# A change to a kernel

A Trainium2 kernel in raw Bass. Each change is traced through the code before it is run; then its result is given, and at the end why.

## The inputs

From the reference program:

~~~python
kernel_name = 'mk_sandwich_d1_jaxref_r2_a587f1'
~~~

The reference program's inputs, by name, type and shape:

~~~text
L0_attn_x: float32 [2, 8192, 512]
L0_attn_W_alpha_w: float32 [512, 512]
L0_attn_W_alpha_b: float32 [512]
L0_attn_W_B_w: float32 [512, 512]
L0_attn_W_B_b: float32 [512]
L0_attn_W_C_w: float32 [512, 512]
L0_attn_W_C_b: float32 [512]
L0_attn_D_param: float32 [512]
L0_attn_ln_w: float32 [512]
L0_attn_ln_b: float32 [512]
L0_ffn_weight: float32 [512, 512]
~~~

## The kernel

This version passes the check below. Parts that the changes do not touch are left out, as marked.

~~~python
from contextlib import ExitStack
import numpy as np
import concourse.bass as bass
from concourse import mybir
ALU = mybir.AluOpType
ACT = mybir.ActivationFunctionType
F32 = mybir.dt.float32
F16 = mybir.dt.float16
AX_X = mybir.AxisListType.X
RMAX = bass.bass_isa.ReduceOp.max
P = 128
EPS = 1e-5
ROUND = 1.5 * 2.0 ** 23
TINY = 1e-30
W_TOP = 2.0 ** 14
N_SCALE = 2.0 ** 11
Z_SCALE = 2.0 ** 10
H_TOP = 2.0 ** 15
LAG_N = 1
LAG_T1 = 2
LAG_D = 4
LAG_AU = 5
LAG_SPLIT = 6
LAG_Y = 9
LAG_Z = 10
LAG_Q = 11
LAG_F = 12
ROUND_BEATS = 16
def gated_scan_ternary_block(nc, x, Wa, ba, WB, bB, WC, bC, D, lw, lb, FW, ident, signs, out):
    B, T, DM = x.shape
    C = DM // P
    G = 4
    TILES = B * T // P
    GT = G * P
    assert B == 2 and C == 4 and DM == 512 and T % (2 * GT) == 0 and C == G
    assert TILES % ROUND_BEATS == 0
    SQ = float(np.sqrt(DM))
    HAD = float(np.float32(1.0 / np.sqrt(DM)))
    XS, DXS, OS, SS = ROUND_BEATS, 8, 4, 16
    with ExitStack() as ctx:
        def sb(name, shape, dt=F32):
            return ctx.enter_context(nc.sbuf_tensor(name, shape, dt))
        def bank(name):
            return ctx.enter_context(nc.psum_tensor(name, [P, DM], F32))
        def sem(name):
            return ctx.enter_context(nc.semaphore(name))
        WaT = sb("WaT", [P, 2, C, DM], F16)
        WBT = sb("WBT", [P, 2, C, DM], F16)
        WCT = sb("WCT", [P, 2, C, DM], F16)
# ... lines 50 to 52 left out
        I128 = sb("I128", [P, P])
# ... lines 54 to 98 left out
        qi = sb("qi", [P, SS, 1])
        Wa_raw, WB_raw = hf[:, 0, :, :], hf[:, 1, :, :]
        Wa_l, WB_l = xt[:, XS - 2 * C:XS - C, :], xt[:, XS - C:XS, :]
        WC_raw = sb("WC_raw", [P, C, DM])
        FW_raw = sb("FW_raw", [P, C, DM])
        WC_s = WB_l
        lwb = ob[:, 0, :]
        lbb = ob[:, 1, :]
        junk = ob[:, 3, :]
        cols = sb("cols", [P, 24, C])
        (ba_c, bB_c, baw, bBw, bap, bBp, rmA, rmB, wiA, wiB, saA, saB, ssq, nrm, ab, sig, isig,
         su, bu, asum, sc, hp, hn, swc) = [cols[:, n, :] for n in range(24)]
        one = sb("one", [P, 8])
        top, gtop, ginv, Gp = [one[:, n:n + 1] for n in range(4)]
        TA, TB, AL, UU, YY, XH, FF, TS = [bank(n) for n in ("TA", "TB", "AL", "UU", "YY", "XH", "FF", "TS")]
        turns = (TS, FF)
        TQ = TS[:, 0:DM // 2].bitcast(F16)
        x_loaded = [sem(f"x_loaded{n}") for n in range(XS)]
        stored = [sem(f"stored{n}") for n in range(OS)]
        wa_loaded = [sem(f"wa_loaded{j}") for j in range(C)]
        wb_loaded = [sem(f"wb_loaded{j}") for j in range(C)]
        (lw_loaded, ident_loaded, row_loaded, d_loaded, wc_loaded, fw_loaded, memset_done,
         prep_v, wl_done, w_scaled, w_turned, w_hi, w_lo, wlb_done, sums_done, norms_done, top_done, wc_hi,
         bnx_done, aggx_done, tx_done, powx_done, nbx_done, r1_done, er_done, gr_done, n1_done,
         T1_done, hi1_done, lo1_done, AL_done, U_done, sig_done, uev_done, scan_done,
         hhi_done, hlo_done, dx_done, db_done, Y_done, yev_done, bny_done, aggy_done, ty_done, powfy_done,
         x1_done, bnz_done, cy_done, aggz_done, tz_done, powz_done, nbz_done, z_done,
         bf1_done, bf2_done, T2_done, hi2_done, lo2_done, XH_done, amax_done, step_done,
         recip_done, q_done, q16_done, T3_done, qT_done, F_done, fev_done, bnf_done, aggf_done, tf_done,
         nbf_done, fin_done, final_done) = [sem(n) for n in (
            "lw_loaded", "ident_loaded", "row_loaded", "d_loaded", "wc_loaded", "fw_loaded", "memset_done",
            "prep_v", "wl_done", "w_scaled", "w_turned", "w_hi", "w_lo", "wlb_done", "sums_done", "norms_done", "top_done", "wc_hi",
            "bnx_done", "aggx_done", "tx_done", "powx_done", "nbx_done", "r1_done", "er_done", "gr_done", "n1_done",
            "T1_done", "hi1_done", "lo1_done", "AL_done", "U_done", "sig_done", "uev_done", "scan_done",
# ... lines 133 to 136 left out
            "nbf_done", "fin_done", "final_done")]
        def wait(eng, s, count):
            if not isinstance(count, int) or count > 0:
                eng.wait_ge(s, count)
        def live(k0, tile):
            return not isinstance(k0, int) or 0 <= k0 + tile < TILES
        def steps_at(steps, k0, s):
            if isinstance(k0, int) and k0 == 0 and s in steps:
                for part in steps[s]:
                    part()
        def beats(eng, beat, last=LAG_F + 1):
            for s in range(ROUND_BEATS):
                beat(0, s)
            with eng.Fori(ROUND_BEATS, TILES - ROUND_BEATS + 1, ROUND_BEATS) as k0:
                for s in range(ROUND_BEATS):
                    beat(k0, s)
            for s in range(last):
                beat(TILES, s)
        def rows(k0, n):
            half = n // (2 * G)
            return (n // G) % 2, k0 * (P // 2) + half * GT + (n % G) * P
        block = ctx.enter_context(nc.Block())
        SUMS_A, SQUARES, SUMS_B, MAGNITUDES = C, 2 * C, 3 * C, 4 * C
        ready = {}
        @block.vector
        def _(dve):
            count = [0]
            def step(ins):
                count[0] += 1
                ins.then_inc(prep_v, 1)
                dve.wait_ge(prep_v, count[0])
            def top_of_rows(first, W_l, rm, blocks):
                for j in blocks:
                    dve.wait_ge(wl_done, first + j + 1)
                    step(nc.vector.tensor_reduce(rm[:, j:j + 1], W_l[:, j, :], AX_X, ALU.max,
                                                 apply_absolute_value=True))
            def row_scales(rm, wi, sa, name):
                step(nc.vector.tensor_scalar(rm, rm, TINY, None, ALU.max))
                step(nc.vector.reciprocal(wi, rm))
                step(nc.vector.tensor_scalar(wi, wi, W_TOP, None, ALU.mult))
                ready[name] = count[0]
                step(nc.vector.tensor_scalar(sa, rm, 1.0 / W_TOP, 1.0 / N_SCALE, ALU.mult, ALU.mult))
            def whole_bias(sums, badd, b_in, b_out, name):
                dve.wait_ge(row_loaded, 3 * 16)
                dve.wait_ge(sums_done, sums)
                step(nc.vector.tensor_tensor(b_out, badd, b_in, ALU.add))
                ready[name] = count[0]
            def low_parts(first, WT):
                for j in range(C):
                    dve.wait_ge(w_hi, first + j + 1)
                    nc.vector.tensor_tensor(WT[:, 1, :, j * P:(j + 1) * P],
                                            turns[j % 2][:, :].rearrange("p (c n) -> p c n", c=C),
                                            WT[:, 0, :, j * P:(j + 1) * P], ALU.subtract).then_inc(w_lo, 1)
            def state_scales():
                step(nc.vector.tensor_scalar(ab, bBp, -1.0, None, ALU.mult))
                step(nc.vector.tensor_tensor(ab, ab, bBp, ALU.max))
                dve.wait_ge(norms_done, 1)
                step(nc.vector.tensor_tensor(nrm, nrm, rmB, ALU.mult))
                step(nc.vector.scalar_tensor_tensor(out=sig, in0=nrm, scalar=SQ * 1.001, in1=ab,
                                                    op0=ALU.mult, op1=ALU.add))
                step(nc.vector.tensor_scalar(sig, sig, T / H_TOP, TINY, ALU.mult, ALU.max))
                ready["sig"] = count[0]
                step(nc.vector.reciprocal(isig, sig))
                step(nc.vector.tensor_tensor(su, saB, isig, ALU.mult))
                step(nc.vector.tensor_tensor(bu, bBp, isig, ALU.mult))
                ready["su"] = count[0]
            def wc_scale():
                dve.wait_ge(w_hi, 3 * C)
                step(nc.vector.tensor_reduce(top, WC_s.rearrange("p c d -> p (c d)"), AX_X, ALU.max,
                                             apply_absolute_value=True))
                ready["top"] = count[0]
                dve.wait_ge(top_done, 1)
                step(nc.vector.tensor_scalar(gtop, gtop, TINY, None, ALU.max))
                step(nc.vector.reciprocal(ginv, gtop))
                step(nc.vector.tensor_scalar(ginv, ginv, W_TOP, None, ALU.mult))
                step(nc.vector.tensor_scalar(Gp, gtop, 1.0 / W_TOP, None, ALU.mult))
                ready["ginv"] = count[0]
            def wc_low():
                dve.wait_ge(wc_hi, 1)
                step(nc.vector.scalar_tensor_tensor(out=WCT[:, 1, :, :].rearrange("p c d -> p (c d)"),
                                                    in0=WC_s.rearrange("p c d -> p (c d)"), scalar=ginv,
                                                    in1=WCT[:, 0, :, :].rearrange("p c d -> p (c d)"),
                                                    op0=ALU.mult, op1=ALU.subtract))
                ready["WC"] = count[0]
            def tern_scales():
                dve.wait_ge(sums_done, MAGNITUDES)
                step(nc.vector.tensor_scalar(sc, asum, 1.0 / DM, 1e-5, ALU.mult, ALU.max))
                step(nc.vector.tensor_scalar(hp, sc, 0.5, None, ALU.mult))
                step(nc.vector.tensor_scalar(hn, sc, -0.5, None, ALU.mult))
                step(nc.vector.tensor_scalar(swc, sc, HAD / Z_SCALE, None, ALU.mult))
            def tern(j):
                step(nc.vector.tensor_scalar(junk, FW_raw[:, j, :], hn[:, j:j + 1], None, ALU.is_lt))
                step(nc.vector.scalar_tensor_tensor(out=FW_raw[:, j, :], in0=FW_raw[:, j, :], scalar=hp[:, j:j + 1],
                                                    in1=junk, op0=ALU.is_gt, op1=ALU.subtract))
                ready["tern", j] = count[0]
            def diagonal():
                for j in range(C):
                    step(nc.vector.tensor_scalar(swbc[:, j * P:(j + 1) * P], I128[:, :], swc[:, j:j + 1],
                                                 None, ALU.mult))
                ready["diag"] = count[0]
            front = {2: [lambda: top_of_rows(0, Wa_l, rmA, range(C)), lambda: row_scales(rmA, wiA, saA, "A")],
                     3: [lambda: top_of_rows(C, WB_l, rmB, range(2))],
                     4: [lambda: top_of_rows(C, WB_l, rmB, range(2, C)), lambda: row_scales(rmB, wiB, saB, "B")],
                     6: [lambda: whole_bias(SUMS_B, bBw, bB_c, bBp, "bB"), state_scales]}
            during = {3: [lambda: low_parts(0, WaT)],
                      5: [lambda: low_parts(C, WBT), lambda: whole_bias(SUMS_A, baw, ba_c, bap, "ba")],
                      7: [wc_scale], 8: [wc_low],
                      9: [tern_scales, lambda: tern(0)],
                      10: [lambda: tern(1), lambda: tern(2)],
                      11: [lambda: tern(3), diagonal]}
            def low_of_rows(k0, t):
                if live(k0, t):
                    par, i = (t // G) % 2, t % G
                    wait(dve, hi1_done, k0 + t + 1)
                    nc.vector.scalar_tensor_tensor(
                        out=nT[:, par, 1, :, i * P:(i + 1) * P], in0=TA[:, :].rearrange("p (c t) -> p c t", c=C),
                        scalar=N_SCALE, in1=nT[:, par, 0, :, i * P:(i + 1) * P],
                        op0=ALU.mult, op1=ALU.subtract).then_inc(lo1_done, 1)
            def beat(k0, s):
                y, z, p, f, a = s - LAG_Y, s - LAG_Z, s - LAG_Q, s - LAG_F, s - LAG_SPLIT
                m, d = s - LAG_N, s - LAG_D
                filling = isinstance(k0, int) and k0 == 0 and s < LAG_AU
                sx, sm, sy, sz, sp_, sf = s % SS, m % SS, y % SS, z % SS, p % SS, f % SS
                sfy = s % SS
                steps_at(front, k0, s)
                if live(k0, a):
                    par, j = (a // G) % 2, a % G
# ... lines 264 to 267 left out
                    start = hf[:, par, j, GT - 1:GT]
                    if isinstance(k0, int) and k0 + a < 2 * G:
                        start = 0.0
                    else:
                        wait(dve, scan_done, k0 + a - 2 * G + 1)
                    nc.vector.tensor_tensor_scan(hf[:, par, j, :], al[:, a % 2, :], UU[:, :], start,
                                                 ALU.mult, ALU.add).then_inc(scan_done, 1)
                if live(k0, z):
                    wait(dve, powz_done, k0 + z + 1)
# ... lines 277 to 298 left out
                if live(k0, m):
# ... lines 300 to 302 left out
                    nc.vector.tensor_scalar(ve_x[:, sm, 1:2], mv_x[:, sm, 1:2], EPS, None,
                                            ALU.add).then_inc(tx_done, 1)
                steps_at(during, k0, s)
                if live(k0, f):
# ... lines 307 to 310 left out
                if live(k0, y):
# ... lines 312 to 315 left out
                    nc.vector.scalar_tensor_tensor(out=yb[:, y % 2, :], in0=YY[:, :], scalar=gr[:, sy, :],
                                                   in1=dx[:, y % DXS, :], op0=ALU.mult,
                                                   op1=ALU.add).then_inc(yev_done, 1)
                if live(k0, f):
                    nc.vector.bn_aggr(mv_f[:, sf, :], st_f[:, sf, :]).then_inc(aggf_done, 1)
# ... lines 321 to 323 left out
                if live(k0, f):
                    wait(dve, aggf_done, k0 + f + 1)
                    nc.vector.tensor_scalar(ve_fy[:, sfy, 0:1], mv_f[:, sf, 1:2], EPS, None, ALU.add).then_inc(tf_done, 1)
                if live(k0, m):
                    wait(dve, powx_done, k0 + m + 1)
# ... lines 329 to 342 left out
                if live(k0, y):
                    wait(dve, aggy_done, k0 + y + 1)
                    nc.vector.tensor_tensor(ve_fy[:, sfy, 1:2], mv_y[:, sy, 1:2], er[:, sy, :],
                                            ALU.add).then_inc(ty_done, 1)
                if filling:
                    low_of_rows(k0, s - LAG_T1)
                if live(k0, d):
# ... lines 350 to 353 left out
                    nc.vector.scalar_tensor_tensor(out=dx[:, d % DXS, :], in0=bCb[:, :], scalar=r1[:, d % SS, :],
                                                   in1=dx[:, d % DXS, :], op0=ALU.mult,
                                                   op1=ALU.add).then_inc(db_done, 1)
                if live(k0, f):
                    wait(dve, powfy_done, k0 + y + 1)
# ... lines 359 to 364 left out
                if live(k0, z):
                    wait(dve, hi2_done, k0 + z + 1)
                    nc.vector.scalar_tensor_tensor(out=zT[:, z % 2, 1, :], in0=TB[:, :], scalar=Z_SCALE,
                                                   in1=zT[:, z % 2, 0, :], op0=ALU.mult,
                                                   op1=ALU.subtract).then_inc(lo2_done, 1)
                if live(k0, y):
                    wait(dve, powfy_done, k0 + y + 1)
                    nc.vector.scalar_tensor_tensor(out=xt[:, y % XS, :], in0=yb[:, y % 2, :], scalar=rs_fy[:, sfy, 1:2],
                                                   in1=xt[:, y % XS, :], op0=ALU.mult,
                                                   op1=ALU.add).then_inc(x1_done, 1)
                    wait(dve, x1_done, k0 + y + 1)
                    nc.vector.bn_stats(st_z[:, sy, :], xt[:, y % XS, :]).then_inc(bnz_done, 1)
# ... lines 377 to 385 left out
                if live(k0, y):
                    wait(dve, aggz_done, k0 + y + 1)
                    nc.vector.tensor_scalar(ve_z[:, sy, :], mv_z[:, sy, 1:2], EPS, None, ALU.add).then_inc(tz_done, 1)
            beats(dve, beat)
        @block.tensor
        def _(pe):
            def turn(n):
                j = n % C
                if n < 2 * C:
                    pe.wait_ge(w_scaled, n + 1)
                elif n < 3 * C:
                    pe.wait_ge(wc_loaded, 2 * 16)
                else:
                    pe.wait_ge(prep_v, ready["tern", j])
                if n >= 2:
                    pe.wait_ge(w_lo if n - 2 < 2 * C else w_hi, n - 1)
                for c in range(C):
                    if n < 2 * C:
                        src = (Wa_l, WB_l)[n // C][:, j, c * P:(c + 1) * P]
                    elif n < 3 * C:
                        src = WC_raw[:, c, j * P:(j + 1) * P]
                    else:
                        src = FW_raw[:, j, c * P:(c + 1) * P]
                    last = nc.tensor.transpose(turns[n % 2][:, c * P:(c + 1) * P], src, I128[:, :])
                last.then_inc(w_turned, 1)
            def row_turn():
                pe.wait_ge(prep_v, ready["diag"])
                pe.wait_ge(w_hi, 4 * C - 1)
                for j in range(C):
                    last = nc.tensor.matmul(TS[:, j * P:(j + 1) * P], ones[:, :], swbc[:, j * P:(j + 1) * P],
                                            start=True, stop=True)
                last.then_inc(w_turned, 1)
            def turns_of(a, b):
                for n in range(a, b):
                    turn(n)
            def last_turns():
                turns_of(3 * C + 1, 4 * C)
                row_turn()
            pe.wait_ge(ident_loaded, 16)
            pe.wait_ge(memset_done, 4)
            after_T1 = {3: [lambda: turns_of(0, C)], 4: [lambda: turns_of(C, C + 2)], 5: [lambda: turns_of(C + 2, 2 * C)],
                        6: [lambda: turns_of(2 * C, 2 * C + 2)], 7: [lambda: turns_of(2 * C + 2, 3 * C)],
                        9: [lambda: pe.wait_ge(prep_v, ready["WC"])],
                        10: [lambda: turn(3 * C)]}
            after_Y = {11: [last_turns]}
            def project(bk, WT, a, i_par, done):
                for p, (wh, nh) in enumerate(((0, 0), (1, 0), (0, 1))):
                    for c in range(C):
                        last = nc.tensor.matmul(bk[:, :], WT[:, wh, c, (a % G) * P:(a % G + 1) * P],
                                                nT[:, i_par, nh, c, :], start=p == 0 and c == 0,
                                                stop=p == 2 and c == C - 1)
                last.then_inc(done, 1)
            def project_states(k0, n):
                if live(k0, n):
                    par, i = (n // G) % 2, n % G
                    wait(pe, yev_done, k0 + n)
                    for c in range(C):
                        if i == 0:
                            wait(pe, hlo_done, k0 + n + c + 1)
                        for hh, wh in ((0, 0), (0, 1), (1, 0)):
                            last = nc.tensor.matmul(YY[:, :], hT[:, par, hh, c, i * P:(i + 1) * P], WCT[:, wh, c, :],
                                                    start=c == 0 and hh == wh == 0, stop=c == C - 1 and hh == 1)
                    last.then_inc(Y_done, 1)
            def beat(k0, s):
                n = s - LAG_T1
                if live(k0, n):
                    wait(pe, n1_done, k0 + n + 1)
                    wait(pe, lo1_done, k0 + n)
                    for c in range(C):
                        last = nc.tensor.transpose(TA[:, c * P:(c + 1) * P], n1[:, n % 2, c * P:(c + 1) * P], I128[:, :])
                    last.then_inc(T1_done, 1)
                steps_at(after_T1, k0, s)
                n = s - LAG_F
                if live(k0, n):
                    wait(pe, qT_done, k0 + n + 1)
                    wait(pe, fev_done, k0 + n)
                    for c in range(C):
                        last = nc.tensor.matmul(FF[:, :], qT[:, n % 2, c * P:(c + 1) * P], ternT[:, c, :],
                                                start=c == 0, stop=c == C - 1)
                    last.then_inc(F_done, 1)
                draining = isinstance(k0, int) and k0 == TILES and s >= LAG_AU
                if not draining or s == LAG_AU:
                    project_states(k0, s - LAG_Y)
                steps_at(after_Y, k0, s)
                a = s - LAG_AU
                if live(k0, a):
                    if a % G == 0:
                        wait(pe, lo1_done, k0 + a + G)
                    wait(pe, sig_done, k0 + a)
                    project(AL, WaT, a, (a // G) % 2, AL_done)
                n = s - LAG_Q
                if live(k0, n):
                    if isinstance(k0, int) and k0 + n == 0:
                        pe.wait_ge(w_hi, 4 * C + 2)
                    wait(pe, q16_done, k0 + n + 1)
                    wait(pe, qT_done, k0 + n)
                    for c in range(C):
                        last = nc.tensor.transpose(TQ[:, c * P:(c + 1) * P], q16[:, n % 2, c * P:(c + 1) * P], I16[:, :])
                    last.then_inc(T3_done, 1)
                n = s - LAG_Z
                if live(k0, n):
                    wait(pe, bf2_done, k0 + n + 1)
                    wait(pe, lo2_done, k0 + n)
                    for c in range(C):
                        last = nc.tensor.transpose(TB[:, c * P:(c + 1) * P], w2[:, n % 2, c * P:(c + 1) * P], I128[:, :])
                    last.then_inc(T2_done, 1)
                if live(k0, a):
                    wait(pe, scan_done, k0 + a)
                    project(UU, WBT, a, (a // G) % 2, U_done)
                if draining:
                    project_states(k0, s + 1 - LAG_Y)
                if live(k0, n):
                    wait(pe, lo2_done, k0 + n + 1)
                    wait(pe, q_done, k0 + n)
                    for c in range(C):
                        for hl in range(2):
                            last = nc.tensor.matmul(XH[:, c * P:(c + 1) * P], zT[:, n % 2, hl, c * P:(c + 1) * P],
                                                    S128[:, :], start=hl == 0, stop=hl == 1)
                    last.then_inc(XH_done, 1)
            beats(pe, beat)
        @block.scalar
        def _(act):
            def scale_rows(name, W_l, wi):
                act.wait_ge(prep_v, ready[name])
                for j in range(C):
                    nc.scalar.activation(W_l[:, j, :], W_l[:, j, :], ACT.Copy,
                                         scale=wi[:, j:j + 1]).then_inc(w_scaled, 1)
            summed = [0]
            def row_sums(func, W_b, sums, blocks, scale=1.0):
                for j in blocks:
                    if summed[0]:
                        act.wait_ge(sums_done, summed[0])
                    nc.scalar.activation(YY[:, :], W_b[:, j, :], func, scale=scale,
                                         accum_out=sums[:, j:j + 1]).then_inc(sums_done, 1)
                    summed[0] += 1
            def bias_sums_A(*blocks):
                act.wait_ge(wlb_done, blocks[-1] + 1)
                row_sums(ACT.Copy, Wa_raw, baw, blocks)
            def bias_sums_B():
                act.wait_ge(wlb_done, 2 * C)
                row_sums(ACT.Copy, WB_raw, bBw, range(C))
            def squares():
                act.wait_ge(w_scaled, 2 * C)
                row_sums(ACT.Square, WB_l, ssq, range(C), 1.0 / W_TOP)
            def magnitudes(*blocks):
                act.wait_ge(fw_loaded, 2 * 16)
                row_sums(ACT.Abs, FW_raw, asum, blocks)
            def high_parts(first, WT):
                for j in range(C):
                    act.wait_ge(w_turned, first + j + 1)
                    nc.scalar.activation(WT[:, 0, :, j * P:(j + 1) * P],
                                         turns[j % 2][:, :].rearrange("p (c n) -> p c n", c=C),
                                         ACT.Copy).then_inc(w_hi, 1)
            def state_scaled(a, b):
                act.wait_ge(prep_v, ready["sig"])
                for j in range(a, b):
                    act.wait_ge(w_turned, 2 * C + j + 1)
                    nc.scalar.activation(WC_s[:, j, :], turns[j % 2][:, :], ACT.Copy,
                                         scale=sig[:, j:j + 1]).then_inc(w_hi, 1)
            def wc_high():
                act.wait_ge(prep_v, ready["ginv"])
                nc.scalar.activation(WCT[:, 0, :, :].rearrange("p c d -> p (c d)"),
                                     WC_s.rearrange("p c d -> p (c d)"), ACT.Copy, scale=ginv).then_inc(wc_hi, 1)
            def tern_out(a, b):
                for j in range(a, b):
                    act.wait_ge(w_turned, 3 * C + j + 1)
                    nc.scalar.activation(ternT[:, :, j * P:(j + 1) * P],
                                         turns[j % 2][:, :].rearrange("p (c n) -> p c n", c=C),
                                         ACT.Copy).then_inc(w_hi, 1)
            def last_out():
                tern_out(1, C)
                act.wait_ge(w_turned, 4 * C + 1)
                nc.scalar.activation(swbc[:, :], TS[:, :], ACT.Copy).then_inc(w_hi, 1)
                nc.scalar.activation(I16[:, :], I128[:, :], ACT.Copy).then_inc(w_hi, 1)
            act.preload_act_table(ACT.Sigmoid)
            front = {4: [lambda: bias_sums_A(0, 1)], 5: [lambda: bias_sums_A(2, 3)],
                     6: [lambda: act.wait_ge(prep_v, ready["su"])]}
            after_hi1 = {2: [lambda: scale_rows("A", Wa_l, wiA)], 3: [lambda: high_parts(0, WaT)],
                         4: [lambda: scale_rows("B", WB_l, wiB)],
                         5: [lambda: high_parts(C, WBT), squares, bias_sums_B, lambda: act.wait_ge(prep_v, ready["ba"])],
                         6: [lambda: state_scaled(0, 2)], 7: [lambda: state_scaled(2, C)],
                         8: [wc_high], 10: [lambda: tern_out(0, 1)]}
            after_z = {11: [last_out]}
            before_n1 = {6: [lambda: magnitudes(0, 1)], 7: [lambda: magnitudes(2, 3)]}
            def beat(k0, s):
                steps_at(front, k0, s)
                a = s - LAG_SPLIT
                if live(k0, a):
                    j = a % G
                    wait(act, U_done, k0 + a + 1)
                    nc.scalar.activation(UU[:, :], UU[:, :], ACT.Identity, bias=bu[:, j:j + 1],
                                         scale=su[:, j:j + 1]).then_inc(uev_done, 1)
                n = s - LAG_T1
                if live(k0, n):
# ... lines 580 to 583 left out
                    nc.scalar.activation(nT[:, par, 0, :, i * P:(i + 1) * P], TA[:, :].rearrange("p (c t) -> p c t", c=C),
                                         ACT.Copy, scale=N_SCALE).then_inc(hi1_done, 1)
                steps_at(after_hi1, k0, s)
                if live(k0, a):
                    par, j = (a // G) % 2, a % G
                    wait(act, scan_done, k0 + a + 1)
                    if j == 0:
                        wait(act, Y_done, k0 + a - G)
                    nc.scalar.activation(hT[:, par, 0, j, :], hf[:, par, j, :], ACT.Copy).then_inc(hhi_done, 1)
                n = s - LAG_Z
                if live(k0, n):
# ... lines 595 to 619 left out
                if live(k0, n):
                    wait(act, T3_done, k0 + n + 1)
                    wait(act, F_done, k0 + n - 1)
                    nc.scalar.activation(qT[:, n % 2, :], TQ[:, :], ACT.Copy).then_inc(qT_done, 1)
                n = s - LAG_Z
                if live(k0, n):
                    wait(act, T2_done, k0 + n + 1)
                    wait(act, XH_done, k0 + n - 1)
                    nc.scalar.activation(zT[:, n % 2, 0, :], TB[:, :], ACT.Copy, scale=Z_SCALE).then_inc(hi2_done, 1)
                n = s - LAG_F
                if live(k0, n):
# ... lines 631 to 649 left out
        def _(pool):
# ... lines 651 to 655 left out
            def products(loaded, W_raw, W_l):
                pool.wait_ge(lw_loaded, 16)
                for j in range(C):
                    pool.wait_ge(loaded[j], 16)
                    nc.gpsimd.tensor_tensor(W_l[:, j, :], W_raw[:, j, :], lwb, ALU.mult).then_inc(wl_done, 1)
            def bias_products(W_raw):
                pool.wait_ge(row_loaded, 3 * 16)
                for j in range(C):
                    nc.gpsimd.tensor_tensor(W_raw[:, j, :], W_raw[:, j, :], lbb, ALU.mult).then_inc(wlb_done, 1)
            def norms():
                pool.wait_ge(sums_done, SQUARES)
                nc.gpsimd.tensor_tensor(nrm, ssq, pw[:, 1:2].broadcast_to([P, C]), ALU.pow).then_inc(norms_done, 1)
            def common_top():
                pool.wait_ge(prep_v, ready["top"])
                pool.partition_all_reduce(gtop, top, P, RMAX).then_inc(top_done, 1)
            front = {2: [lambda: products(wa_loaded, Wa_raw, Wa_l), lambda: pool.wait_ge(d_loaded, 16)],
                     3: [lambda: products(wb_loaded, WB_raw, WB_l)],
                     4: [lambda: bias_products(Wa_raw)], 5: [lambda: bias_products(WB_raw)],
                     6: [norms], 12: [lambda: pool.wait_ge(w_hi, 4 * C + 2)]}
            after_powx = {7: [common_top]}
            def halves(ap, stage):
                if stage == 1:
                    return ap[:, 0:DM // 2], ap[:, DM // 2:DM]
                v = ap.rearrange("p (g h b) -> p g h b", g=2, h=2)
                return v[:, :, 0, :], v[:, :, 1, :]
            def beat(k0, s):
                y, z, f, a = s - LAG_Y, s - LAG_Z, s - LAG_F, s - LAG_SPLIT
                steps_at(front, k0, s)
                if live(k0, a):
                    par, j = (a // G) % 2, a % G
                    wait(pool, hhi_done, k0 + a + 1)
                    nc.gpsimd.tensor_tensor(hT[:, par, 1, j, :], hf[:, par, j, :], hT[:, par, 0, j, :],
                                            ALU.subtract).then_inc(hlo_done, 1)
                if live(k0, z):
                    wait(pool, z_done, k0 + z + 1)
                    wait(pool, bf2_done, k0 + z)
                    (a0, a1), (o0, o1) = halves(zb[:, z % 2, :], 1), halves(w1[:, :], 1)
                    nc.gpsimd.tensor_tensor(o0, a0, a1, ALU.add)
                    nc.gpsimd.tensor_tensor(o1, a0, a1, ALU.subtract).then_inc(bf1_done, 1)
                n = s - LAG_N
                if live(k0, n):
                    q = n % SS
                    wait(pool, tx_done, k0 + n + 1)
                    nc.gpsimd.tensor_tensor(rs_x[:, q, :], ve_x[:, q, :], pw[:, 0:2], ALU.pow).then_inc(powx_done, 1)
                steps_at(after_powx, k0, s)
                if live(k0, z):
                    wait(pool, bf1_done, k0 + z + 1)
                    wait(pool, T2_done, k0 + z - 1)
                    (a0, a1), (o0, o1) = halves(w1[:, :], 2), halves(w2[:, z % 2, :], 2)
                    nc.gpsimd.tensor_tensor(o0, a0, a1, ALU.add)
                    nc.gpsimd.tensor_tensor(o1, a0, a1, ALU.subtract).then_inc(bf2_done, 1)
                if live(k0, y) or live(k0, f):
# ... lines 708 to 718 left out
                if live(k0, f):
                    wait(pool, fin_done, k0 + f + 1)
                    nc.gpsimd.tensor_tensor(ob[:, f % OS, :], ob[:, f % OS, :], xt[:, f % XS, :],
                                            ALU.add).then_inc(final_done, 1)
                if live(k0, y):
                    q = y % SS
# ... lines 725 to 728 left out
        def _(sp):
            def load(k0, n):
                b, t0 = rows(k0, n)
                wait(sp, final_done, k0 + n - XS + 1)
                sp.dma_start(xt[:, n % XS, :], x[b, bass.ds(t0, P), :]).then_inc(x_loaded[n % XS], 16)
            def row(v):
                return v.rearrange("(a d) -> a d", a=1).broadcast_to([P, DM])
            load(0, 0)
            sp.dma_start(lwb, row(lw)).then_inc(lw_loaded, 16)
            for j in range(2):
                sp.dma_start(Wa_raw[:, j, :], Wa[j * P:(j + 1) * P, :]).then_inc(wa_loaded[j], 16)
            sp.dma_start(I128[:, :], ident[:, :]).then_inc(ident_loaded, 16)
            load(0, 1)
            for j in range(2, C):
                sp.dma_start(Wa_raw[:, j, :], Wa[j * P:(j + 1) * P, :]).then_inc(wa_loaded[j], 16)
            sp.dma_start(Dbc[:, :], row(D)).then_inc(d_loaded, 16)
            sp.dma_start(lbb, row(lb)).then_inc(row_loaded, 16)
            sp.dma_start(ba_c, ba.rearrange("(j p) -> p j", p=P), allow_slow_non_contiguous=True).then_inc(row_loaded, 16)
            sp.dma_start(bB_c, bB.rearrange("(j p) -> p j", p=P), allow_slow_non_contiguous=True).then_inc(row_loaded, 16)
            load(0, 2)
            for j in range(C):
                sp.dma_start(WB_raw[:, j, :], WB[j * P:(j + 1) * P, :]).then_inc(wb_loaded[j], 16)
            for n in range(3, C + 2):
                load(0, n)
            sp.dma_start(WC_raw[:, :, :], WC.rearrange("(j p) d -> p j d", p=P)).then_inc(wc_loaded, 16)
            sp.dma_start(bCb[:, :], row(bC)).then_inc(wc_loaded, 16)
            sp.dma_start(FW_raw[:, :, :], FW.rearrange("(j p) d -> p j d", p=P)).then_inc(fw_loaded, 16)
            for n in range(C + 2, 2 * C):
                load(0, n)
            sp.dma_start(S128[:, :], signs[:, :]).then_inc(fw_loaded, 16)
            def beat(k0, s):
                n = s - XS
                if live(k0, n):
                    b, t0 = rows(k0, n)
                    wait(sp, final_done, k0 + n + 1)
                    sp.dma_start(out[b, bass.ds(t0, P), :], ob[:, n % OS, :]).then_inc(stored[n % OS], 16)
                if live(k0, s) and not (isinstance(k0, int) and k0 + s < 2 * C):
                    if isinstance(k0, int) and k0 + s == XS - 2 * C:
                        sp.wait_ge(w_turned, C)
                    if isinstance(k0, int) and k0 + s == XS - C:
                        sp.wait_ge(prep_v, ready["WC"])
                    load(k0, s)
            beats(sp, beat, XS)
            for n in range(OS):
                sp.wait_ge(stored[n], 16 * TILES // OS)
_INS = ["L0_attn_x", "L0_attn_W_alpha_w", "L0_attn_W_alpha_b", "L0_attn_W_B_w", "L0_attn_W_B_b", "L0_attn_W_C_w",
        "L0_attn_W_C_b", "L0_attn_D_param", "L0_attn_ln_w", "L0_attn_ln_b", "L0_ffn_weight"]
def kernel(**inputs):
# ... lines 777 to 785 left out
    for name, a in given:
        arrays[f"in_{name}_dram"] = a
        args.append(nc.dram_tensor(f"in_{name}_dram", a.shape, mybir.dt.from_np(a.dtype), kind="ExternalInput").ap())
    x = given[0][1]
    args.append(nc.dram_tensor("out_0_dram", x.shape, mybir.dt.float32, kind="ExternalOutput").ap())
# ... lines 791 to 794 left out
~~~

## The check

Each version is built for the chip and then run in the instruction-level simulator with its race detector on. The run must end, and the outputs must be finite and agree with the reference within bounds. A version can fail by a data race, a semaphore race, a deadlock, NaN or inf, wrong values, a read of memory that it has not written, or a refusal by the build. The simulator fills memory that was never written with NaN and refuses most reads of bytes that still belong to an earlier tile. The race detector takes semaphore waits and drains, with what follows from them, as order. Queue order serves between TensorE's matmuls and transposes, except in the row-tile case below; on another engine it does not order a compute instruction's write after an earlier compute instruction's read, whatever the distance. It also counts as data races, when nothing orders them, two engines on one PSUM bank and 32-partition quadrant, reads included; two matmuls from different row tiles of one tiling mode into one bank and quadrant; and two Pool instructions in which different Q7 cores both read or both write the same 16 partitions, the cores being counted from each operand's start partition. A wait on an engine's compute instruction covers its earlier compute instructions. Most reads of SBUF or PSUM bytes last written under another tensor's name are refused, padding included.

## Change 1, to the kernel above

~~~diff
--- before.py
+++ after.py
@@ -111,7 +111,8 @@
         one = sb("one", [P, 8])
         top, gtop, ginv, Gp = [one[:, n:n + 1] for n in range(4)]
         TA, TB, AL, UU, YY, XH, FF, TS = [bank(n) for n in ("TA", "TB", "AL", "UU", "YY", "XH", "FF", "TS")]
-        turns = (TS, FF)
+        def turned(n):
+            return (TS, FF, XH, TB)[n % 4] if n < 3 * C else (TS, FF)[n % 2]
         TQ = TS[:, 0:DM // 2].bitcast(F16)
         x_loaded = [sem(f"x_loaded{n}") for n in range(XS)]
         stored = [sem(f"stored{n}") for n in range(OS)]
@@ -156,7 +157,7 @@
             half = n // (2 * G)
             return (n // G) % 2, k0 * (P // 2) + half * GT + (n % G) * P
         block = ctx.enter_context(nc.Block())
-        SUMS_A, SQUARES, SUMS_B, MAGNITUDES = C, 2 * C, 3 * C, 4 * C
+        SQUARES, BIAS_SUMS, MAGNITUDES = C, 2 * C, 3 * C
         ready = {}
         @block.vector
         def _(dve):
@@ -176,16 +177,21 @@
                 step(nc.vector.tensor_scalar(wi, wi, W_TOP, None, ALU.mult))
                 ready[name] = count[0]
                 step(nc.vector.tensor_scalar(sa, rm, 1.0 / W_TOP, 1.0 / N_SCALE, ALU.mult, ALU.mult))
-            def whole_bias(sums, badd, b_in, b_out, name):
+            def whole_bias_A():
                 dve.wait_ge(row_loaded, 3 * 16)
-                dve.wait_ge(sums_done, sums)
-                step(nc.vector.tensor_tensor(b_out, badd, b_in, ALU.add))
-                ready[name] = count[0]
+                dve.wait_ge(sums_done, BIAS_SUMS)
+                step(nc.vector.tensor_tensor(bap, baw, ba_c, ALU.add))
+                ready["ba"] = count[0]
+            def whole_bias_B():
+                for j in range(C):
+                    dve.wait_ge(wlb_done, C + j + 1)
+                    step(nc.vector.tensor_reduce(bBw[:, j:j + 1], WB_raw[:, j, :], AX_X, ALU.add))
+                step(nc.vector.tensor_tensor(bBp, bBw, bB_c, ALU.add))
             def low_parts(first, WT):
                 for j in range(C):
                     dve.wait_ge(w_hi, first + j + 1)
                     nc.vector.tensor_tensor(WT[:, 1, :, j * P:(j + 1) * P],
-                                            turns[j % 2][:, :].rearrange("p (c n) -> p c n", c=C),
+                                            turned(first + j)[:, :].rearrange("p (c n) -> p c n", c=C),
                                             WT[:, 0, :, j * P:(j + 1) * P], ALU.subtract).then_inc(w_lo, 1)
             def state_scales():
                 step(nc.vector.tensor_scalar(ab, bBp, -1.0, None, ALU.mult))
@@ -237,9 +243,9 @@
             front = {2: [lambda: top_of_rows(0, Wa_l, rmA, range(C)), lambda: row_scales(rmA, wiA, saA, "A")],
                      3: [lambda: top_of_rows(C, WB_l, rmB, range(2))],
                      4: [lambda: top_of_rows(C, WB_l, rmB, range(2, C)), lambda: row_scales(rmB, wiB, saB, "B")],
-                     6: [lambda: whole_bias(SUMS_B, bBw, bB_c, bBp, "bB"), state_scales]}
+                     6: [whole_bias_A, whole_bias_B, state_scales]}
             during = {3: [lambda: low_parts(0, WaT)],
-                      5: [lambda: low_parts(C, WBT), lambda: whole_bias(SUMS_A, baw, ba_c, bap, "ba")],
+                      5: [lambda: low_parts(C, WBT)],
                       7: [wc_scale], 8: [wc_low],
                       9: [tern_scales, lambda: tern(0)],
                       10: [lambda: tern(1), lambda: tern(2)],
@@ -397,8 +403,9 @@
                     pe.wait_ge(wc_loaded, 2 * 16)
                 else:
                     pe.wait_ge(prep_v, ready["tern", j])
-                if n >= 2:
-                    pe.wait_ge(w_lo if n - 2 < 2 * C else w_hi, n - 1)
+                back = 4 if n < 3 * C else 2
+                if n >= back:
+                    pe.wait_ge(w_lo if n - back < 2 * C else w_hi, n - back + 1)
                 for c in range(C):
                     if n < 2 * C:
                         src = (Wa_l, WB_l)[n // C][:, j, c * P:(c + 1) * P]
@@ -406,7 +413,7 @@
                         src = WC_raw[:, c, j * P:(j + 1) * P]
                     else:
                         src = FW_raw[:, j, c * P:(c + 1) * P]
-                    last = nc.tensor.transpose(turns[n % 2][:, c * P:(c + 1) * P], src, I128[:, :])
+                    last = nc.tensor.transpose(turned(n)[:, c * P:(c + 1) * P], src, I128[:, :])
                 last.then_inc(w_turned, 1)
             def row_turn():
                 pe.wait_ge(prep_v, ready["diag"])
@@ -423,8 +430,8 @@
                 row_turn()
             pe.wait_ge(ident_loaded, 16)
             pe.wait_ge(memset_done, 4)
-            after_T1 = {3: [lambda: turns_of(0, C)], 4: [lambda: turns_of(C, C + 2)], 5: [lambda: turns_of(C + 2, 2 * C)],
-                        6: [lambda: turns_of(2 * C, 2 * C + 2)], 7: [lambda: turns_of(2 * C + 2, 3 * C)],
+            after_T1 = {2: [lambda: turns_of(0, C)], 4: [lambda: turns_of(C, 2 * C)],
+                        6: [lambda: turns_of(2 * C, 3 * C)],
                         9: [lambda: pe.wait_ge(prep_v, ready["WC"])],
                         10: [lambda: turn(3 * C)]}
             after_Y = {11: [last_turns]}
@@ -518,12 +525,9 @@
                     nc.scalar.activation(YY[:, :], W_b[:, j, :], func, scale=scale,
                                          accum_out=sums[:, j:j + 1]).then_inc(sums_done, 1)
                     summed[0] += 1
-            def bias_sums_A(*blocks):
-                act.wait_ge(wlb_done, blocks[-1] + 1)
-                row_sums(ACT.Copy, Wa_raw, baw, blocks)
-            def bias_sums_B():
-                act.wait_ge(wlb_done, 2 * C)
-                row_sums(ACT.Copy, WB_raw, bBw, range(C))
+            def bias_sums():
+                act.wait_ge(wlb_done, C)
+                row_sums(ACT.Copy, Wa_raw, baw, range(C))
             def squares():
                 act.wait_ge(w_scaled, 2 * C)
                 row_sums(ACT.Square, WB_l, ssq, range(C), 1.0 / W_TOP)
@@ -534,13 +538,13 @@
                 for j in range(C):
                     act.wait_ge(w_turned, first + j + 1)
                     nc.scalar.activation(WT[:, 0, :, j * P:(j + 1) * P],
-                                         turns[j % 2][:, :].rearrange("p (c n) -> p c n", c=C),
+                                         turned(first + j)[:, :].rearrange("p (c n) -> p c n", c=C),
                                          ACT.Copy).then_inc(w_hi, 1)
             def state_scaled(a, b):
                 act.wait_ge(prep_v, ready["sig"])
                 for j in range(a, b):
                     act.wait_ge(w_turned, 2 * C + j + 1)
-                    nc.scalar.activation(WC_s[:, j, :], turns[j % 2][:, :], ACT.Copy,
+                    nc.scalar.activation(WC_s[:, j, :], turned(2 * C + j)[:, :], ACT.Copy,
                                          scale=sig[:, j:j + 1]).then_inc(w_hi, 1)
             def wc_high():
                 act.wait_ge(prep_v, ready["ginv"])
@@ -550,7 +554,7 @@
                 for j in range(a, b):
                     act.wait_ge(w_turned, 3 * C + j + 1)
                     nc.scalar.activation(ternT[:, :, j * P:(j + 1) * P],
-                                         turns[j % 2][:, :].rearrange("p (c n) -> p c n", c=C),
+                                         turned(3 * C + j)[:, :].rearrange("p (c n) -> p c n", c=C),
                                          ACT.Copy).then_inc(w_hi, 1)
             def last_out():
                 tern_out(1, C)
@@ -558,11 +562,10 @@
                 nc.scalar.activation(swbc[:, :], TS[:, :], ACT.Copy).then_inc(w_hi, 1)
                 nc.scalar.activation(I16[:, :], I128[:, :], ACT.Copy).then_inc(w_hi, 1)
             act.preload_act_table(ACT.Sigmoid)
-            front = {4: [lambda: bias_sums_A(0, 1)], 5: [lambda: bias_sums_A(2, 3)],
-                     6: [lambda: act.wait_ge(prep_v, ready["su"])]}
+            front = {6: [lambda: act.wait_ge(prep_v, ready["su"])]}
             after_hi1 = {2: [lambda: scale_rows("A", Wa_l, wiA)], 3: [lambda: high_parts(0, WaT)],
                          4: [lambda: scale_rows("B", WB_l, wiB)],
-                         5: [lambda: high_parts(C, WBT), squares, bias_sums_B, lambda: act.wait_ge(prep_v, ready["ba"])],
+                         5: [lambda: high_parts(C, WBT), squares, bias_sums, lambda: act.wait_ge(prep_v, ready["ba"])],
                          6: [lambda: state_scaled(0, 2)], 7: [lambda: state_scaled(2, C)],
                          8: [wc_high], 10: [lambda: tern_out(0, 1)]}
             after_z = {11: [last_out]}
@@ -670,9 +673,8 @@
                 pool.partition_all_reduce(gtop, top, P, RMAX).then_inc(top_done, 1)
             front = {2: [lambda: products(wa_loaded, Wa_raw, Wa_l), lambda: pool.wait_ge(d_loaded, 16)],
                      3: [lambda: products(wb_loaded, WB_raw, WB_l)],
-                     4: [lambda: bias_products(Wa_raw)], 5: [lambda: bias_products(WB_raw)],
                      6: [norms], 12: [lambda: pool.wait_ge(w_hi, 4 * C + 2)]}
-            after_powx = {7: [common_top]}
+            after_powx = {4: [lambda: bias_products(Wa_raw)], 5: [lambda: bias_products(WB_raw)], 7: [common_top]}
             def halves(ap, stage):
                 if stage == 1:
                     return ap[:, 0:DM // 2], ap[:, DM // 2:DM]
~~~

### Trace

1. The diff, hunk by hunk.
- `turned(n)` replaces `turns`: banks TS, FF, XH, TB in rotation for n<12, then TS, FF.
- Sum totals become SQUARES=4, BIAS_SUMS=8, MAGNITUDES=12.
- `whole_bias_A` and `whole_bias_B` replace `whole_bias`; B reduces `WB_raw` on VectorE into `bBw`.
- `low_parts` reads `turned(first + j)`.
- VectorE `front[6]` becomes A, B, `state_scales`; `during[5]` loses the "ba" step.
- PE `turn` looks back 4 for n<12, else 2, and writes `turned(n)`.
- `after_T1`: turns 0..3 at beat 2, 4..7 at beat 4, 8..11 at beat 6.
- ScalarE: one `bias_sums`, no `bias_sums_B`; new bank names in three readers; front 4 and 5 gone; `after_hi1[5]` reordered.
- Pool: both `bias_products` move from front 4/5 to `after_powx` 4/5.

2. Does a turn overwrite a bank still being read? Turns 0..3 take TS, FF, XH, TB fresh. Turn 4 (TS) waits `w_lo` 1; turn 7 (TB) waits `w_lo` 4. Turn 8 waits `w_lo` 5, turn 11 `w_lo` 8. Each `low_parts` instruction first waits `w_hi` first+j+1, so its `w_lo` implies that ScalarE has also left the bank. Turn 12 (TS) waits `w_hi` 11; its last reader was state 8 at `w_hi` 9. Turn 13 (FF) waits `w_hi` 12; its last reader had `w_hi` 10. Turn 14 waits `w_hi` 13, turn 15 waits 14, and `row_turn` waits 15. Every reuse follows its last reader.

3. Can ScalarE and VectorE meet in one bank? For j, VectorE waits for ScalarE's `w_hi` of that j, while ScalarE moves on to the next bank. The Trainium skill's PSUM page counts read against read in one bank and quadrant as a collision, and this wait keeps them apart.

4. XH and TB have new early users. Their regular writers are `T2` into TB and the `XH` matmuls, live from s=10 (LAG_Z). Turn 10 and 11 readers in `state_scaled` give `w_hi` 11 and 12. At beat 9 PE waits `ready["WC"]`, which follows `wc_scale`'s `dve.wait_ge(w_hi, 3 * C)`. The regular writes come after that; printed code shows no other early user of either bank.

5. Do the earlier turns still have their sources? Beat 2: T1 for n=0 precedes the turns, so ScalarE's hi1 can run, then `scale_rows("A")` raises `w_scaled` to 4. It needs `ready["A"]` from VectorE front 2, which needs `wl_done` 4 from Pool front 2. None needs PE beat 3. Beat 4: turn 7 needs `w_scaled` 8 from ScalarE beat 4, after hi1 for n=2, whose T1 PE issued before the turns. `w_lo` 4 comes from VectorE beat 3. No cycle.

6. PE beat 5 loses its turns, and with them the waits up to `w_lo` 6. Are `project(AL, WaT, 0, ...)` and `project(UU, WBT, 0, ...)` still ordered? WaT: turn 7 waited `w_lo` 4 at beat 4, which covers all WaT parts. WBT needs `w_lo` 8. In beat 5 PE waits `lo1_done` 4 before AL; at s=5 `filling` is false, so that increment's place in VectorE's beat is left out. The old waits stopped at `w_lo` 6, which already left blocks 7 and 8 to this same `lo1_done` 4, since UU's `scan_done` count is 0. So the removed waits were not what ordered the whole of WBT; for the unchanged kernel to be free of that race, `lo1_done` 4 must follow `low_parts(C, WBT)`, and the diff does not touch that placing.

7. Does `sums_done` count right? ScalarE beat 5 runs `squares` (1..4), `bias_sums` (5..8); beats 6 and 7 run magnitudes (9..12). `norms` waits 4, `whole_bias_A` 8, `tern_scales` 12. Each sum waits for the previous one, so YY and the semaphore have one ordered writer. All match.

8. The risk of deadlock: ScalarE waits `ready["ba"]` at its beat 5, while VectorE now produces it in front 6. What does VectorE need to finish beat 5? `low_parts(C, WBT)` needs `w_hi` 8, raised before that wait. hi1 for n=3 is also before it. powx 5 comes from Pool, before `after_powx`. The d section uses d=1; its waits (350 to 353) and 329 to 342 are left out. Printed `dx` work for tile 1 needs nothing evident from ScalarE's late beat 5, which handles tile 4's n1 and the first sigmoid. Then `whole_bias_A` needs `row_loaded` 48 and `sums_done` 8, the latter needing `wlb_done` 4 from Pool beat 4. It comes before `whole_bias_B`, so "ba" does not wait on Pool's later `bias_products(WB_raw)`. No cycle found in the printed lines.

9. ScalarE front 6 waits "su": VectorE needs `wlb_done` 8 (Pool `after_powx[5]`) and `norms_done` (Pool front 6, `sums_done` 4). Pool's beat 5 needs `tx_done` 5, which VectorE gives in beat 5. This resolves. `ready["ba"]` is set while the VectorE block is traced, before ScalarE's; "bB" has no printed reader.

10. `whole_bias_B`: `WB_raw` is `hf[:, 1]`, f32 in SBUF. Pool's product for block j gives `wlb_done` 4+j+1, which is awaited. `tensor_reduce` along X writes a [P,1] column, a free-axis reduction that the Trainium skill's VectorE page allows. Each `step` waits for itself, so `bBp` reads finished `bBw`. `bB_c` is covered by A's `row_loaded` wait.

11. Is hf overwritten too early? The scan at beat 6 writes `hf[:, 0, 0]`; front 6 has waited `sums_done` 8, after ScalarE's reads of `Wa_raw`. `hf[:, 1]` is scanned from beat 10, long after the stepped reductions. Pool's in-place products follow its own earlier reads: by beat 5 it has waited `tx_done` values behind VectorE's `wl_done` 8 wait, and for Wa behind `wl_done` 4.

12. `state_scaled` rewrites `WB_l`, which `squares` and turns 4..7 read. `ready["sig"]` follows `norms_done`, hence `sums_done` 4, and `w_turned` 9 covers the turns. YY's first PE use at beat 9 follows `ready["WC"]`, behind `wc_hi`, which ScalarE issues after the magnitudes.

13. Weighing: no certain fault appears. The riskiest new access is "ba" across beats, closed by VectorE's beat 5 needing only ScalarE work ahead of `act.wait_ge(prep_v, ready["ba"])`; next is UU's read of WBT, resting on `lo1_done` 4. Left-out VectorE waits keep a little doubt for deadlock. The forecast is a pass.

Verdict before the run: it passes the check (chance of passing: 86 in 100).

### Result

The version failed with a data race.

~~~text
RaceCondition: Single-core race (core 0)
READ(WBT) without proper synchronization with prior op WRITE(WBT) which is Activation instruction #21, but this READ is only synchronized with Activation instructions through #20.
Prior Instruction I-4914 : ACT Activation wait:S[w_turned]>=5 out=[dt.float16@WBT_set:[[4096, 128], [512, 4], [1, 128]]] in=[dt.float32@TS_set:[[512, 128], [1, 512]], 0, 1, 0] func=ActivationFunctionType.Copy  update:S[w_hi]++1
Current Instruction I-2425 :  PE Matmult out=[dt.float32@UU_set:[[512, 128], [1, 512]]] in=[dt.float16@nT_set:[[8192, 128], [1, 512]], dt.float16@WBT_set:[[4096, 128], [1, 128]]] start_tensor_calc=True stop_tensor_calc=False tile_size=(128, 128) tile_position=(0, 0) 
~~~

## Trying a fix

The message has ScalarE's instruction #21, the first piece of `high_parts(C, WBT)` with `w_turned` at 5, writing WBT's high half while a PE matmul into UU reads it, ordered after ScalarE only through #20. In beat 5, `project(UU, WBT, 0, ...)` reads only column block 0, whose parts end at `w_hi` 5 and `w_lo` 5. The old turns 6 and 7 waited there for `w_lo` 5 and 6; the change moved them to beat 4 with `back = 4`, so turn 7 waits only for 4. Step 6 trusted `lo1_done` 4, which likely precedes `low_parts(C, WBT)`. A repair must order `w_lo` 5 before UU. In beat 6, turn 11 waits for 8, covering blocks 1 to 3; WaT has `w_lo` 4. Only beat 5 of `after_T1` lacks a wait.

~~~diff
--- before.py
+++ after.py
@@ -432,4 +432,5 @@
             pe.wait_ge(memset_done, 4)
             after_T1 = {2: [lambda: turns_of(0, C)], 4: [lambda: turns_of(C, 2 * C)],
+                        5: [lambda: pe.wait_ge(w_lo, C + 1)],
                         6: [lambda: turns_of(2 * C, 3 * C)],
                         9: [lambda: pe.wait_ge(prep_v, ready["WC"])],
~~~

`w_lo` 5 follows VectorE's low part and, through its `w_hi` 5 wait, ScalarE's instruction #21, so both halves of block 0 are finished before UU reads them. The wait stands after T1 of beat 5, where the passing kernel waited for `w_lo` 6, and turn 4 is already issued, so it adds no cycle. What remains is a fault hidden behind this one, chiefly ScalarE's beat 5 wait for "ba" against left-out VectorE waits; a pass is likelier. Chance of passing: 86 in 100.

The patched version passed the check.

The run confirms that waiting for `w_lo` 5 in beat 5 closes the race and that no deadlock follows in the simulator; the patched version was not run on a chip. The patch cures the fault and keeps the four-bank rotation. Its place, `after_T1`, also holds back `project(AL, WaT, 0, ...)`, which does not need that count; directly before the UU projection would do too. "Likely precedes" was a guess about left-out lines, but the message bears it out: PE had waited for `lo1_done` 4 and was still ordered only through #20.

## Why change 1 failed

The Trainium skill's overview has engines run independently and synchronize only through semaphores, so a matmul needs a wait that reaches the writes of the slice it reads. For UU's first read, the waits inside the old beat 5 turns gave that order as a side effect; for a=0 the `sig_done` and `scan_done` counts are 0 and emit nothing. A chip could therefore multiply by unwritten weights (not run).

The trace in hindsight. Step 6 looked at the right place and closed it wrongly. It stated "WBT needs `w_lo` 8". That "the removed waits were not what ordered the whole of WBT" is true of the four blocks together, but it does not follow that `lo1_done` 4 had to supply the order. The slice in `project`, `WT[:, wh, c, (a % G) * P:(a % G + 1) * P]`, was not evaluated; at a=0 it is one block. The old version was thus protected without any help from `lo1_done`, and its passing proved nothing about that semaphore. Nor did the old waits leave "blocks 7 and 8" to `lo1_done` 4: the old turns 8 and 9 waited for `w_lo` 7 and 8 in beat 6, before UU reads those blocks in beats 7 and 8.

The printed ScalarE order also gave a warning: `steps_at(after_hi1, k0, s)` comes after hi1, so the `hi1_done` 4 that `low_of_rows` awaits for tile 3 does not cover `high_parts(C, WBT)`.

Step 13 repeated the error by resting UU's read on `lo1_done` 4. Its leading risk, "ba" across beats, led to no deadlock in the patched version, which keeps that code. Step 1 also misreads one hunk, without effect on the verdict: `after_hi1[5]` is not reordered, `bias_sums` only takes the place of `bias_sums_B`.

To carry over. When a change moves setup work that carries semaphore waits to another beat or lengthens its buffer rotation, list what each removed wait ordered and the exact slice that each later consumer reads, then check that the remaining waits, directly or through another engine's waits, still order the writes of that slice before the read.
